# A change to a kernel

A Trainium2 kernel in Tile for eight cores. Each change is traced through the code before it is run; then its result is given, and at the end why.

## The inputs

From the reference program:

~~~python
kernel_name = 'mk_seq_preln_d1_jaxref_r8_c1e600'
_drawn_inputs = setup_float32
def setup_float32(seed: int=0):
    np.random.seed(seed)
    _w = jnp.asarray
    def _L0_attn_setup():
        import jax, jax.numpy as jnp
        import numpy as np
        import math
        N_HEADS = 16
        def _rope_tables(seq_len, head_dim):
            pos = jnp.arange(seq_len, dtype=jnp.float32)
            freqs = jnp.exp(jnp.arange(0, head_dim, 2, dtype=jnp.float32) * (-math.log(10000.0) / head_dim))
            angles = pos[:, None] * freqs[None, :]
            cos_emb = jnp.zeros((seq_len, head_dim), jnp.float32).at[:, 0::2].set(jnp.cos(angles))
            sin_emb = jnp.zeros((seq_len, head_dim), jnp.float32).at[:, 1::2].set(jnp.sin(angles))
            return (cos_emb, sin_emb)
        key = jax.random.key(0)
        ks = jax.random.split(key, 5)
        B, S, D = (2, 256, 128)
        scale = 1.0 / math.sqrt(D)
        return {'x': jax.random.normal(ks[0], (B, S, D), jnp.float32), 'Wq': jax.random.normal(ks[1], (D, D), jnp.float32) * scale, 'Wk': jax.random.normal(ks[2], (D, D), jnp.float32) * scale, 'Wv': jax.random.normal(ks[3], (D, D), jnp.float32) * scale, 'Wo': jax.random.normal(ks[4], (D, D), jnp.float32) * scale}
    _L0_attn_in = _L0_attn_setup()
    def _L0_ffn_setup():
        import jax, jax.numpy as jnp
        import numpy as np
        B, S, H, F, E = (4, 256, 128, 512, 8)
        key = jax.random.key(0)
        ks = jax.random.split(key, 8)
        s = 1.0 / np.sqrt(H)
        sf = 1.0 / np.sqrt(F)
        return {'x': jax.random.normal(ks[0], (B, S, H), jnp.float32), 'wr': jax.random.uniform(ks[1], (H, E), jnp.float32, -s, s), 'br': jax.random.uniform(ks[2], (E,), jnp.float32, -s, s), 'w1': jax.random.uniform(ks[3], (E, H, F), jnp.float32, -s, s), 'b1': jax.random.uniform(ks[4], (E, F), jnp.float32, -s, s), 'w2': jax.random.uniform(ks[5], (E, F, H), jnp.float32, -sf, sf), 'b2': jax.random.uniform(ks[6], (E, H), jnp.float32, -sf, sf)}
    _L0_ffn_in = _L0_ffn_setup()
    _d = {'L0_attn_x': _L0_attn_in['x'], 'L0_attn_Wq': _L0_attn_in['Wq'], 'L0_attn_Wk': _L0_attn_in['Wk'], 'L0_attn_Wv': _L0_attn_in['Wv'], 'L0_attn_Wo': _L0_attn_in['Wo'], 'L0_ffn_wr': _L0_ffn_in['wr'], 'L0_ffn_br': _L0_ffn_in['br'], 'L0_ffn_w1': _L0_ffn_in['w1'], 'L0_ffn_b1': _L0_ffn_in['b1'], 'L0_ffn_w2': _L0_ffn_in['w2'], 'L0_ffn_b2': _L0_ffn_in['b2']}
    _x0 = _d['L0_attn_x']
    _d['L0_attn_x'] = jax.random.normal(jax.random.fold_in(jax.random.key(0), 1), (4, 1024, 128), dtype=_x0.dtype)
    del _x0
    return _d
def setup_float32(seed=0):
    import zlib
    import numpy as np
    out = dict(_drawn_inputs(seed))
    spreads = {}
    factors = {'L0_ffn_b1': 3.119}
    for name, (base, spread) in spreads.items():
        noise = np.random.default_rng([zlib.crc32(name.encode()), seed]).standard_normal(out[name].shape)
        drawn = base * np.exp(spread * noise) if base else spread * noise
        out[name] = jnp.asarray(drawn.astype(out[name].dtype))
    for name, factor in factors.items():
        out[name] = (out[name] * factor).astype(out[name].dtype)
    return out
def setup_inputs():
    return {k: jnp.asarray(v).astype(jnp.bfloat16) for k, v in setup_float32(0).items()}
~~~

## The kernel

This version passes the check below.

~~~python
import math
import ml_dtypes
import numpy as np
import concourse.bass as bass
from concourse import mybir
DT = mybir.dt
A = mybir.AluOpType
AF = mybir.ActivationFunctionType
AX = mybir.AxisListType.X
ENG = mybir.EngineType
BF, F32, F16 = DT.bfloat16, DT.float32, DT.float16
S, D, H, HD, E, F = 1024, 128, 16, 8, 8, 512
EPS = 1e-5
NT = 4
P = "L0_attn_"
G = "L0_ffn_"
def input_shard_spec():
    return {P + "x": (("core_a", "core_b"), None, None)}
def _tables():
    pos = np.arange(S, dtype=np.float64)
    fr = np.exp(np.arange(0, HD, 2, dtype=np.float64) * (-math.log(10000.0) / HD))
    ang = pos[:, None] * fr[None, :]
    t = np.zeros((2, 128, 512), np.float64)
    for half in range(2):
        for q in range(NT):
            tok = half * 512 + np.arange(128) * NT + q
            cols = q * 128 + np.arange(128)
            for j in range(4):
                for i in range(4):
                    t[half, 32 * j + 2 * i, cols] = np.cos(ang[tok, i])
                    t[half, 32 * j + 2 * i + 1, cols] = -np.sin(ang[tok, i])
                t[half, 32 * j + 8, cols] = 1.0
    sel = np.zeros((128, 512), np.float32)
    for h in range(H):
        g, j = divmod(h, 4)
        for r in range(8):
            sel[h * 8 + 2 * (r // 2), g * 128 + 32 * j + r] = 1.0
    ident = np.eye(128, dtype=np.float32)
    cb = np.concatenate([sel, ident], 1).astype(ml_dtypes.bfloat16)
    bcol = np.zeros((128, 1), np.float32)
    for j in range(4):
        bcol[32 * j + 8] = 1.0
    iota = np.tile(np.arange(8, dtype=np.float32)[None], (128, 1))
    cf = np.concatenate([bcol, iota], 1).astype(np.float32)
    return t.astype(np.float16), cb, cf
def kernel(tc, ins, outs):
    nc = tc.nc
    tab_np, cb_np, cf_np = _tables()
    tab_d = nc.inline_tensor(tab_np, name="rope_tab")
    cb_d = nc.inline_tensor(cb_np, name="const_bf")
    cf_d = nc.inline_tensor(cf_np, name="const_f32")
    x_d = ins[P + "x"]
    out = outs[0]
    V = nc.vector
    kp = tc.sbuf_pool(name="keep", bufs=1)
    wp = tc.sbuf_pool(name="work", bufs=2)
    ep = tc.sbuf_pool(name="pexp", bufs=5)
    ppv = tc.psum_pool(name="ppv", bufs=1)
    pms = tc.psum_pool(name="pms", bufs=1)
    with kp as kp, wp as wp, ep as ep, ppv as ppv, pms as pms:
        with tc.manual_schedule(engines={ENG.PE, ENG.Activation, ENG.DVE, ENG.SP}):
            _body(tc, nc, ins, out, x_d, tab_d, cb_d, cf_d, kp, wp, ep, ppv, pms)
def _body(tc, nc, ins, out, x_d, tab_d, cb_d, cf_d, kp, wp, ep, ppv, pms):
    V, T, ACT, PL = nc.vector, nc.tensor, nc.scalar, nc.gpsimd
    psc_cm = tc.psum_pool(name="psc", bufs=2)
    psc = psc_cm.__enter__()
    def view(ap, shape, dt):
        ap = ap[: shape[0], :]
        if dt == BF:
            ap = ap.bitcast(BF)
        ap = ap[:, : int(np.prod(shape[1:]))]
        if len(shape) == 3:
            ap = ap.rearrange("p (a b) -> p a b", b=shape[2])
        return ap
    def ms(shape, dt=F32):
        return view(pms.tile([128, 512], F32, name="ms")[:], shape, dt)
    half = nc.sync.partition_id() % 2
    hs = [half, 1 - half]
    xo = [kp.tile([128, 4, 128], BF, name=f"xo{s}") for s in range(2)]
    tab = [kp.tile([128, 512], F16, name=f"tab{s}") for s in range(2)]
    cb = kp.tile([128, 640], BF, name="cb")
    cf = kp.tile([128, 9], F32, name="cf")
    wq = kp.tile([128, 128], BF, name="wq")
    wk = kp.tile([128, 128], BF, name="wk")
    wv = kp.tile([128, 128], BF, name="wv")
    wo_ = kp.tile([128, 128], BF, name="wo_")
    w1 = kp.tile([128, E, F], BF, name="w1")
    w2 = [kp.tile([128, E, 128], BF, name=f"w2_{c}") for c in range(4)]
    wr = kp.tile([128, E], BF, name="wr")
    br = kp.tile([1, E], BF, name="br")
    b1 = kp.tile([E, F], BF, name="b1")
    b2 = kp.tile([E, 128], BF, name="b2")
    xr = x_d[0].rearrange("(h p q) d -> h p q d", h=2, q=NT)
    sel, ident = cb[:, 0:512], cb[:, 512:640]
    bcol, iota8 = cf[:, 0:1], cf[:, 1:9]
    ACT.dma_start(out=wq[:], in_=ins[P + "Wq"][:, :])
    ACT.dma_start(out=cb[:], in_=cb_d[:, :])
    SP = nc.sync
    SP.dma_start(out=xo[0][:], in_=xr[bass.ds(hs[0], 1)].squeeze(0))
    SP.dma_start(out=wk[:], in_=ins[P + "Wk"][:, :])
    SP.dma_start(out=xo[1][:], in_=xr[bass.ds(hs[1], 1)].squeeze(0))
    SP.dma_start(out=tab[0][:], in_=tab_d[bass.ds(hs[0], 1)].squeeze(0))
    SP.dma_start(out=cf[:], in_=cf_d[:, :])
    SP.dma_start(out=wv[:], in_=ins[P + "Wv"][:, :])
    SP.dma_start(out=tab[1][:], in_=tab_d[bass.ds(hs[1], 1)].squeeze(0))
    SP.dma_start(out=wo_[:], in_=ins[P + "Wo"][:, :])
    SP.dma_start(out=wr[:], in_=ins[G + "wr"][:, :])
    SP.dma_start(out=br[:], in_=ins[G + "br"][:].unsqueeze(0))
    SP.dma_start(out=b1[:], in_=ins[G + "b1"][:, :])
    SP.dma_start(out=b2[:], in_=ins[G + "b2"][:, :])
    SP.dma_start(out=w1[:], in_=ins[G + "w1"][:, :, :].rearrange("e h f -> h e f"))
    w2r = ins[G + "w2"][:, :, :].rearrange("e (c f) h -> c f e h", c=4)
    for c in range(4):
        SP.dma_start(out=w2[c][:], in_=w2r[c])
    epsc = kp.tile([128, 1], F32, name="epsc")
    PL.memset(epsc[:], EPS)
    scr = kp.tile([128, 1], F32, name="scr")
    vsp = [kp.tile([128, 4, H, 9], BF, name=f"vsp{s}") for s in range(2)]
    PL.memset(vsp[0][:], 1.0)
    mhalf = kp.tile([128, 4], F32, name="mhalf")
    PL.memset(mhalf[:], -0.5)
    ones_b = kp.tile([1, 128], BF, name="ones_b")
    PL.memset(ones_b[:], 1.0)
    PL.memset(vsp[1][:], 1.0)
    xnT = [kp.tile([128, 4, 128], BF, name=f"xnT{s}") for s in range(2)]
    ksp = [[kp.tile([128, 512], BF, name=f"ksp{g}{s}") for s in range(2)] for g in range(4)]
    q0 = [kp.tile([128, 128], BF, name=f"q0{g}") for g in range(4)]
    qsp = [None] + [kp.tile([128, 4, 128], BF, name=f"qsp{b}") for b in range(1, 4)]
    wtq = kp.tile([128, 512], BF, name="wtq")
    wtk = kp.tile([128, 512], BF, name="wtk")
    wvT = kp.tile([128, 128], BF, name="wvT")
    woT = kp.tile([128, 128], BF, name="woT")
    ACT.activation(scr[:], epsc[:], AF.Sqrt)
    pw = psc.tile([128, 3, 512], F32, name="sc")
    T.matmul(pw[:, 0, :], lhsT=wq[:], rhs=sel, start=True, stop=True)
    ACT.activation(wtq[:], pw[:, 0, :], AF.Copy)
    pj = psc.tile([128, 3, 512], F32, name="sc")
    T.matmul(pj[:, 0, :], lhsT=wk[:], rhs=sel, start=True, stop=True)
    pre = ppv.tile([128, 512], F32, name="pv")
    def spin0(n, cols):
        for _ in range(n):
            T.matmul(pre[:, 0:cols], lhsT=ident, rhs=sel[:, 0:cols], start=True, stop=True)
    spin0(4, 512)
    class LN:
        pass
    ln = []
    for s in range(2):
        o = LN()
        o.st = kp.tile([128, 4, 6], F32, name=f"st{s}")
        o.m2, o.d2, o.v2, o.rs, o.ve = (kp.tile([128, 4], F32, name=f"{n}{s}") for n in ("m2", "d2", "v2", "rs", "ve"))
        o.xn = [kp.tile([128, 128], BF, name=f"xn{s}{q}") for q in range(4)]
        ln.append(o)
    def bnst(s):
        for q in range(4):
            V.bn_stats(ln[s].st[:, q, :], xo[s][:, q, :])
    def var(s):
        o = ln[s]
        V.tensor_tensor(o.d2[:], o.st[:, :, 1], o.st[:, :, 4], A.subtract)
        V.tensor_tensor(o.v2[:], o.st[:, :, 2], o.st[:, :, 5], A.add)
        V.tensor_tensor(o.d2[:], o.d2[:], o.d2[:], A.mult)
        V.scalar_tensor_tensor(o.v2[:], o.d2[:], 32.0, o.v2[:], A.mult, A.add)
    def mean(s):
        o = ln[s]
        V.tensor_tensor(o.m2[:], o.st[:, :, 1], o.st[:, :, 4], A.add)
        V.tensor_scalar(o.m2[:], o.m2[:], 0.5, None, A.mult)
    def norm(s, q):
        o = ln[s]
        V.tensor_scalar(o.xn[q][:], xo[s][:, q, :], o.m2[:, q : q + 1], o.rs[:, q : q + 1], A.subtract, A.mult)
    bnst(0)
    var(0)
    mean(0)
    ACT.activation(ln[0].ve[:], ln[0].v2[:], AF.Sqrt, scale=1.0 / 128, bias=epsc[:])
    ACT.activation(wtk[:], pj[:, 0, :], AF.Copy)
    ACT.activation(scr[:], epsc[:], AF.Exp)
    def bn1(q):
        V.bn_stats(ln[1].st[:, q, :], xo[1][:, q, :])
    bn1(0)
    V.reciprocal(ln[0].rs[:], ln[0].ve[:])
    pt = ms([128, 4, 128], BF)
    for q in range(4):
        norm(0, q)
        T.transpose(pt[:, q, :], ln[0].xn[q][:], ident)
        spin0(1 if q < 3 else 5, 128)
    bn1(1)
    bn1(2)
    bn1(3)
    V.tensor_copy(xnT[0][:], pt)
    var(1)
    V.tensor_scalar(ln[1].ve[:], ln[1].v2[:], 1.0 / 128, EPS, A.mult, A.add)
    PL.tensor_tensor(ln[1].rs[:], ln[1].ve[:], mhalf[:], A.pow)
    mean(1)
    def kproj(g, s, dst):
        T.matmul(
            dst,
            lhsT=wtk[:, g * 128 : g * 128 + 128],
            rhs=xnT[s][:].rearrange("p q t -> p (q t)"),
            start=True,
            stop=True,
        )
        V.scalar_tensor_tensor(ksp[g][s][:], dst, bcol, tab[s][:], A.add, A.mult)
    def qmm(b, g, dst):
        T.matmul(dst, lhsT=wtq[:, g * 128 : g * 128 + 128], rhs=xnT[0][:, b, :], start=True, stop=True)
    def qblock(b):
        dst = ms([128, 4, 128])
        for g in range(4):
            qmm(b, g, dst[:, g, :])
        V.tensor_tensor(
            qsp[b][:], dst, tab[0][:, b * 128 : b * 128 + 128].unsqueeze(1).to_broadcast([128, 4, 128]), A.mult
        )
    def vproj(s):
        pp = ms([128, 4, 128])
        for q in range(4):
            T.matmul(pp[:, q, :], lhsT=xnT[s][:, q, :], rhs=wvT[:], start=True, stop=True)
        V.tensor_copy(vsp[s][:, :, :, 0:8], pp.rearrange("p q (h r) -> p q h r", r=8))
    def q0rope(g):
        V.tensor_tensor(q0[g][:], pj[:, 2, g * 128 : g * 128 + 128], tab[0][:, 0:128], A.mult)
    def full_ppv():
        return ppv.tile([128, 512], F32, name="pv")
    qmm(0, 0, pj[:, 1, 0:128])
    V.tensor_tensor(q0[0][:], pj[:, 1, 0:128], tab[0][:, 0:128], A.mult)
    kproj(0, 0, pw[:, 0, :])
    for g in range(1, 4):
        qmm(0, g, pj[:, 2, g * 128 : g * 128 + 128])
    q0rope(1)
    kproj(1, 0, full_ppv()[:])
    T.matmul(pj[:, 0, 0:128], lhsT=wv[:], rhs=ident, start=True, stop=True)
    ACT.activation(wvT[:], pj[:, 0, 0:128], AF.Copy)
    for g in range(2, 4):
        q0rope(g)
    def start1():
        for q in range(4):
            norm(1, q)
        kproj(2, 0, ms([128, 512]))
    def start2():
        pt = view(full_ppv()[:], [128, 4, 128], BF)
        for q in range(4):
            T.transpose(pt[:, q, :], ln[1].xn[q][:], ident)
        vproj(0)
        V.tensor_copy(xnT[1][:], pt)
    def wo_t():
        pp = ms([128, 128])
        T.matmul(pp, lhsT=wo_[:], rhs=ident, start=True, stop=True)
        V.tensor_copy(woT[:], pp)
    def qb(b):
        return lambda: qblock(b)
    def kp_(g, s):
        return lambda: kproj(g, s, ms([128, 512]))
    chain = [
        ("M", 0, 1 if f is wo_t else 4, f)
        for f in (
            start1, start2, kp_(3, 0), kp_(0, 1), kp_(1, 1), lambda: vproj(1),
            kp_(2, 1), kp_(3, 1), qb(1), wo_t, qb(2), qb(3),
        )
    ]
    pvt = {}
    ctxq = [kp.tile([128, 128], BF, name=f"ctxq{b}") for b in range(4)]
    def qk(grp, warm=0):
        sc = psc.tile([128, 3, 512], F32, name="sc")
        for _ in range(warm):
            T.matmul(sc[:, 2, :], lhsT=ident, rhs=sel, start=True, stop=True)
        for a in range(4):
            for u, (b, g, m, j) in enumerate(grp):
                q = q0[g][32 * j : 32 * j + 32, :] if b == 0 else qsp[b][32 * j : 32 * j + 32, g, :]
                T.matmul(
                    sc[:, u, a * 128 : a * 128 + 128],
                    lhsT=ksp[g][m][32 * j : 32 * j + 32, a * 128 : a * 128 + 128],
                    rhs=q,
                    start=True,
                    stop=True,
                )
        n = len(grp)
        pe = ep.tile([128, 3, 512], BF, name="pe")
        ACT.activation(pe[:, :n, :], sc[:, :n, :], AF.Exp, scale=1.0 / math.sqrt(HD))
        return pe
    def normctx(b, h0, h1):
        n = h1 - h0
        rc = wp.tile([128, n, 1], F32, name="rc")
        V.reciprocal(rc[:], pvt[b][0][:, h0:h1, 8:9])
        V.tensor_tensor(
            ctxq[b][:, h0 * 8 : h1 * 8].rearrange("p (j r) -> p j r", r=8),
            pvt[b][0][:, h0:h1, 0:8],
            rc[:].to_broadcast([128, n, 8]),
            A.mult,
        )
    def two_runs(full, c0):
        step = 144 - c0
        return full[:, c0 : c0 + 2 * step].rearrange("p (a c) -> p a c", a=2)[:, :, 0:9]
    def pv(unit, pe, u):
        b, g, m, j = unit
        h = 4 * g + j
        first = b not in pvt
        if first:
            full = ppv.tile([128, 512], F32, name="pv")
            pvt[b] = full[:, 0:144].rearrange("p (h r) -> p h r", r=9), full
        for a in range(4):
            T.matmul(
                two_runs(pvt[b][1], 9 * h),
                lhsT=pe[:, u, a * 128 : a * 128 + 128],
                rhs=vsp[m][:, a, h, :].unsqueeze(1).to_broadcast([128, 2, 9]),
                start=first and a == 0,
                stop=m == 1 and a == 3,
                skip_group_check=True,
            )
    x1s = [kp.tile([128, 128], F32, name=f"x1_{b}") for b in range(4)]
    ohs = [kp.tile([128, E], F32, name=f"oh_{b}") for b in range(4)]
    ohTs = [kp.tile([E, 128], BF, name=f"ohT_{b}") for b in range(4)]
    hst = [kp.tile([128, 4, 128], F32, name=f"hst_{b}") for b in range(3)]
    hT = [[kp.tile([128, 2, 128], BF, name=f"hT_{b}{c}") for c in range(2)] for b in range(4)]
    ob = [kp.tile([128, n, 128], BF, name=f"ob{n}{i}") for i, n in enumerate((2, 1, 1))]
    env = {}
    def ctx_t(b, pt):
        T.matmul(pt, lhsT=ctxq[b][:], rhs=ident, start=True, stop=True)
        cT = wp.tile([128, 128], BF, name="cT")
        V.tensor_copy(cT[:], pt)
        env["cT", b] = cT
    def wo(b, py):
        T.matmul(py, lhsT=env["cT", b][:], rhs=woT[:], start=True, stop=True)
        x1 = x1s[b]
        V.tensor_tensor(x1[:], py, xo[0][:, b, :], A.add)
        st2 = wp.tile([128, 6], F32, name="st2")
        mv = wp.tile([128, 2], F32, name="mv")
        V.bn_stats(st2[:], x1[:])
        V.bn_aggr(mv[:], st2[:])
        ve = wp.tile([128, 1], F32, name="ve")
        V.tensor_scalar(ve[:], mv[:, 1:2], EPS, None, A.add)
        r2 = wp.tile([128, 1], F32, name="r2")
        PL.tensor_tensor(r2[:], ve[:], mhalf[:, 0:1], A.pow)
        env["ln", b] = mv, r2
    def ln_post(b):
        mv, r2 = env["ln", b]
        xn2 = wp.tile([128, 128], F32, name="xn2")
        V.tensor_scalar(xn2[:], x1s[b][:], mv[:, 0:1], r2[:], A.subtract, A.mult)
        hi = wp.tile([128, 128], BF, name="hi")
        V.tensor_copy(hi[:], xn2[:])
        lo = wp.tile([128, 128], BF, name="lo")
        V.tensor_tensor(lo[:], xn2[:], hi[:], A.subtract)
        env["hl", b] = hi, lo
    def x_t(b, px, st):
        for i in range(2):
            T.matmul(px[:, i, :], lhsT=env["hl", b][i][:], rhs=ident, start=st, stop=True, skip_group_check=True)
        xT = wp.tile([128, 2, 128], BF, name="xT")
        V.tensor_copy(xT[:], px)
        env["xT", b] = xT
    def router(b, pr, st):
        xT = env["xT", b]
        T.matmul(pr, lhsT=xT[:, 0, :], rhs=wr[:], start=st, stop=False, skip_group_check=True)
        T.matmul(pr, lhsT=xT[:, 1, :], rhs=wr[:], start=False, stop=False, skip_group_check=True)
        T.matmul(pr, lhsT=ones_b[:], rhs=br[:], start=False, stop=True, skip_group_check=True)
        m8 = wp.tile([128, 8], F32, name="m8")
        i8 = wp.tile([128, 8], DT.uint32, name="i8")
        lg = wp.tile([128, E], F32, name="lg")
        V.tensor_copy(lg[:], pr)
        V.max(m8[:], lg[:])
        V.max_index(i8[:], m8[:], lg[:])
        oh = wp.tile([128, E], BF, name="oh")
        V.tensor_scalar(oh[:], iota8, i8[:, 0:1], None, A.is_equal)
        PL.tensor_copy(ohs[b][:], oh[:])
        env["oh", b] = oh
    def oh_t(b, po):
        T.matmul(po, lhsT=env["oh", b][:], rhs=ident, start=True, stop=True)
        V.tensor_copy(ohTs[b][:], po)
    def xm_alloc(b):
        env["xm", b] = [wp.tile([128, 4, 128], BF, name=f"xm{i}") for i in range(2)]
        return env["xm", b]
    def xm_mul(b, i, mask):
        V.tensor_tensor(
            env["xm", b][i][:], mask, env["xT", b][:, 0, :].unsqueeze(1).to_broadcast([128, 4, 128]), A.mult
        )
    def f1mm(b, fc, e, dst):
        if e < E:
            T.matmul(
                dst,
                lhsT=w1[:, e, fc * 128 : fc * 128 + 128],
                rhs=env["xm", b][e // 4][:, e % 4, :],
                start=e == 0,
                stop=False,
            )
        else:
            T.matmul(dst, lhsT=b1[:, fc * 128 : fc * 128 + 128], rhs=ohTs[b][:], start=False, stop=True)
    def masks(b, pm):
        oh = env["oh", b]
        for e in range(E):
            T.transpose(pm[:, e, :], oh[:, e : e + 1].to_broadcast([128, 128]), ident)
        xm_alloc(b)
        for i in range(2):
            xm_mul(b, i, pm[:, 4 * i : 4 * i + 4, :])
    f1 = []
    free = [True]
    def f1_push(b):
        def part(c2, lo, hi):
            def go():
                if lo == 0:
                    env["ph"] = ms([128, 2, 128])
                for k in range(lo, hi):
                    f1mm(b, 2 * c2 + k // 9, k % 9, env["ph"][:, k // 9, :])
                if hi == 18:
                    V.tensor_copy(hst[b][:, 2 * c2 : 2 * c2 + 2, :], env["ph"])
            return go
        for c2 in range(2):
            f1.extend([(k == 2, part(c2, 6 * k, 6 * k + 6)) for k in range(3)])
    def spin(n):
        cur = pvt[max(pvt)][1] if pvt else None
        for _ in range(n):
            if cur is not None:
                T.matmul(
                    cur[:, 144:248], lhsT=ident, rhs=sel[:, 0:104], start=False, stop=False, skip_group_check=True
                )
    def masks_f1(b):
        masks(b, ms([128, 8, 128], BF))
    def oh_f1(b):
        oh_t(b, ms([E, 128]))
        f1_push(b)
    def ffn_chain(b):
        def reg(c0, c1):
            return pvt[b + 1][1][:, c0:c1]
        return [
            ("M", 1, 1, lambda: ctx_t(b, ms([128, 128]))),
            ("M", 1, 1, lambda: wo(b, ms([128, 128]))),
            ("N", 1, 0, lambda: ln_post(b)),
            ("P", 1, 2, lambda: x_t(b, reg(256, 512).rearrange("p (a t) -> p a t", a=2), False)),
            ("P", 1, 0, lambda: router(b, reg(248, 256), False)),
            ("M", 2, 8, lambda: masks_f1(b)),
            ("M", 1, 1, lambda: oh_f1(b)),
        ]
    units = []
    for b in range(4):
        if b == 0:
            order = [(g, m) for m in range(2) for g in range(4)]
        else:
            order = [(g, m) for g in range(4) for m in range(2)]
        units += [(b, g, m, j) for g, m in order for j in range(4)]
    groups = [units[i : i + 3] for i in range(0, len(units), 3)]
    tick = [0]
    def choose():
        tick[0] += 1
        did, n, fns = False, 0, []
        if chain:
            kind, delay, cost, fn = chain[0]
            if tick[0] >= env.get("last", 0) + delay and (kind != "M" or free[0]):
                chain.pop(0)
                fns.append(fn)
                env["last"] = tick[0]
                did = kind == "M"
                n = cost * 128
        if not did and f1:
            free[0], fn = f1.pop(0)
            fns.insert(0, fn)
            n += 683
        return n, fns
    def fill(want=880):
        n, fns = choose()
        spin(-(-(want - n) // 104))
        for fn in fns:
            fn()
    pes = [qk(groups[0])]
    fill()
    pes.append(qk(groups[1], 3))
    fill()
    todo = []
    for i, grp in enumerate(groups):
        if i + 2 < len(groups):
            pes.append(qk(groups[i + 2], 2 if i < 2 else 0))
        todo += [(unit, pes[i], u) for u, unit in enumerate(grp)]
        done = None
        while todo and done is None:
            unit, pe, u = todo.pop(0)
            pv(unit, pe, u)
            if unit[1:] == (3, 1, 3):
                done = unit[0]
        n, fns = choose()
        if i + 2 < len(groups):
            spin(-(-(880 - n) // 104))
        if done is not None:
            normctx(done, 0, 16)
            if done < 3:
                chain += ffn_chain(done)
                env["last"] = tick[0]
        for fn in fns:
            fn()
    print("left", len(f1), len(chain))
    while chain:
        fill(0)
    psc_cm.__exit__(None, None, None)
    with tc.psum_pool(name="pt", bufs=4) as ptl, tc.psum_pool(name="pch", bufs=2) as pch:
        _tail(locals())
def _tail(L):
    class O:
        pass
    o = O()
    o.__dict__.update(L)
    tc, nc, V, T, ACT, PL, SP = o.tc, o.nc, o.V, o.T, o.ACT, o.PL, o.SP
    env, kp, wp, ptl, hT, hst, ohTs, ohs, x1s, ob, w2, b2, ident = (
        o.env, o.kp, o.wp, o.ptl, o.hT, o.hst, o.ohTs, o.ohs, o.x1s, o.ob, o.w2, o.b2, o.ident
    )
    ms = o.ms
    def bank():
        return ptl.tile([128, 512], F32, name="t")[:]
    def cbank(shape, dt=F32):
        return o.view(o.pch.tile([128, 512], F32, name="c")[:], shape, dt)
    def gelu(b, c2, src):
        ACT.activation(hT[b][c2][:], src, AF.Gelu)
    for b in range(2):
        for c2 in range(2):
            gelu(b, c2, hst[b][:, 2 * c2 : 2 * c2 + 2, :])
    def ffn1(b):
        for c2 in range(2):
            ph = cbank([128, 2, 128])
            for c in range(2):
                for e in range(9):
                    o.f1mm(b, 2 * c2 + c, e, ph[:, c, :])
                    if e in (2, 5, 8):
                        yield
            gelu(b, c2, ph)
    pfs = {}
    def select(b, eh):
        pr = wp.tile([128, 4, 128], BF, name=f"prod{eh}")
        pfv = pfs[b][eh].rearrange("p (e h) -> p e h", e=4)
        if eh == 0:
            for e in range(4):
                ACT.activation(pr[:, e, :], pfv[:, e, :], AF.Copy, scale=ohs[b][:, e : e + 1])
        else:
            V.tensor_tensor(pr[:], pfv, ohs[b][:, 4:8].unsqueeze(2).to_broadcast([128, 4, 128]), A.mult)
        env["prod", b, eh] = pr
    def mm2(b):
        pfs[b] = [bank() for _ in range(2)]
        order = [(eh, c) for eh in range(2) for c in range(4)]
        if b == 3:
            order = [(0, 0), (0, 1), (1, 0), (1, 1), (0, 2), (0, 3), (1, 2), (1, 3)]
        for eh, c in order:
            T.matmul(
                pfs[b][eh],
                lhsT=hT[b][c // 2][:, c % 2, :],
                rhs=w2[c][:, 4 * eh : 4 * eh + 4, :].rearrange("p e h -> p (e h)"),
                start=c == 0,
                stop=c == 3,
            )
            if c == 3:
                select(b, eh)
            yield
    def acc2(b):
        po = o.ppv.tile([128, 512], F32, name="pv")[:, 0:128]
        prod = [env["prod", b, eh] for eh in range(2)]
        T.matmul(po, lhsT=ohTs[b][:], rhs=b2[:], start=True, stop=False)
        if b < 3:
            V.tensor_tensor(prod[0][:], prod[0][:], prod[1][:], A.add)
            prod = prod[:1]
        n = 4 * len(prod)
        for e in range(n):
            T.matmul(po, lhsT=ident, rhs=prod[e // 4][:, e % 4, :], start=False, stop=e == n - 1)
        V.tensor_tensor(ob[max(b - 1, 0)][:, b if b < 2 else 0, :], po, x1s[b][:], A.add)
        yield
    def bg():
        while o.f1:
            o.f1.pop(0)[1]()
            yield
        for c2 in range(2):
            gelu(2, c2, hst[2][:, 2 * c2 : 2 * c2 + 2, :])
        yield from mm2(0)
        yield from mm2(1)
        yield from acc2(0)
        yield from mm2(2)
        yield from acc2(1)
    w = bg()
    def more(n):
        for _ in range(n):
            next(w, None)
    more(2)
    o.ctx_t(3, cbank([128, 128]))
    more(2)
    o.wo(3, cbank([128, 128]))
    more(9)
    o.ln_post(3)
    more(1)
    o.x_t(3, cbank([128, 2, 128]), True)
    more(2)
    o.router(3, cbank([128, 8]), True)
    more(4)
    o.masks(3, ms([128, 8, 128], BF))
    more(3)
    o.oh_t(3, cbank([E, 128]))
    for _ in ffn1(3):
        pass
    more(100)
    dst = o.out[:, :, :].flatten().rearrange("(r p q) -> p r q", r=8, p=128)
    ev = [kp.tile([128, 8, n * 128], BF, name=f"ev{i}") for i, n in enumerate((2, 1, 1))]
    def exchange(i):
        n = (2, 1, 1)[i] * 128
        c0 = (0, 256, 384)[i]
        src = ob[i][:].rearrange("p t d -> p (t d)")
        with tc.collective(replica_groups=[list(range(8))], shared_outs=[ev[i][:]], sems=1) as cc:
            (recv,) = cc.sems
            inc = cc.remote_dma_broadcast_einops(ev[i][:], src, remote_sem=recv, repeat="R p f -> S p R f")
            cc.wait_inc(recv, inc if isinstance(inc, int) else 16, acquire=[ev[i][:]])
        SP.dma_start(out=dst[:, :, c0 : c0 + n], in_=ev[i][:])
    exchange(0)
    m3 = mm2(3)
    for _ in range(4):
        next(m3)
    for _ in acc2(2):
        pass
    exchange(1)
    for _ in m3:
        pass
    for _ in acc2(3):
        pass
    exchange(2)
~~~

## The check

Each version is built for the chip and then run in the instruction-level simulator with its race detector on. The run must end, and the outputs must be finite and agree with the reference within bounds. A version can fail by a data race, a semaphore race, a deadlock, NaN or inf, wrong values, a read of memory that it has not written, or a refusal by the build. The simulator fills memory that was never written with NaN and refuses most reads of bytes that still belong to an earlier tile. Tile gives a tile its slot at its first write; tiles of one tag take their slots in the order in which the code first writes them, while other ready work may be reordered; a deadlock over slots is found when the kernel is built.

## Change 1, to the kernel above

~~~diff
--- before.py
+++ after.py
@@ -9,6 +9,7 @@
 AX = mybir.AxisListType.X
 ENG = mybir.EngineType
 BF, F32, F16 = DT.bfloat16, DT.float32, DT.float16
+LIMIT = 0.0
 S, D, H, HD, E, F = 1024, 128, 16, 8, 8, 512
 EPS = 1e-5
 NT = 4
@@ -245,16 +246,96 @@
         return lambda: qblock(b)
     def kp_(g, s):
         return lambda: kproj(g, s, ms([128, 512]))
+    wtg = kp.tile([128, 2, 64], BF, name="wtg")
+    def guard(s):
+        if s == 0:
+            for i, w in enumerate((wtq, wtk)):
+                PL.tensor_copy(
+                    wtg[:, i, :].rearrange("p (h r) -> p h r", r=4),
+                    w[:].rearrange("p (h r) -> p h r", r=32)[:, :, 0:8:2],
+                )
+        dst = ms([128, 512])
+        T.matmul(
+            dst,
+            lhsT=wtg[:].rearrange("p a b -> p (a b)"),
+            rhs=xnT[s][:].rearrange("p q t -> p (q t)"),
+            start=True,
+            stop=True,
+        )
+        V.tensor_reduce(gmax[:, s : s + 1], dst, axis=AX, op=A.max, apply_absolute_value=True)
+    def flag():
+        gm = kp.tile([128, 1], BF, name="gm")
+        gr = kp.tile([1, 128], F32, name="gr")
+        gp = kp.tile([1, 64], F32, name="gp")
+        gb = kp.tile([1, 16], F32, name="gb")
+        g1 = kp.tile([1, 1], F32, name="g1")
+        V.tensor_tensor(gm[:], gmax[:, 0:1], gmax[:, 1:2], A.max)
+        row = ms([1, 128])
+        T.matmul(row, lhsT=gm[:], rhs=ident, start=True, stop=True)
+        V.tensor_copy(gr[:], row)
+        V.tensor_tensor(gp[:], gr[:, 0:64], gr[:, 64:128], A.mult)
+        V.reduce_sum(gb[:], gp[:].rearrange("p (h r) -> p h r", r=4), axis=AX)
+        V.reduce_max(g1[:], gb[:], axis=AX)
+        V.tensor_scalar(unsafe[:], g1[:], LIMIT * math.sqrt(HD), None, A.is_gt)
+    def slow(nlast):
+        nm = len(groups) - nlast
+        V.memset(spread[:], 0.0)
+        for b in range(4):
+            for g in range(4):
+                qa = q0[g][:] if b == 0 else qsp[b][:, g, :]
+                for j in range(4):
+                    r = slice(32 * j, 32 * j + 32)
+                    sc = psc.tile([128, 3, 512], F32, name="sc")
+                    for m in range(2):
+                        T.matmul(sc[:, m, :], lhsT=qa[r, :], rhs=ksp[g][m][r, :], start=True, stop=True)
+                    mx = wp.tile([128, 1], F32, name="mx")
+                    V.reduce_max(mx[:], sc[:, 0:2, :].rearrange("p a b -> p (a b)"), axis=AX)
+                    c = g * 128 + 32 * j + 8
+                    V.tensor_scalar(spread[:, c : c + 1], mx[:], -1.0, None, A.mult)
+                pm = ms([128, 128])
+                T.matmul(pm, lhsT=spread[:, g * 128 : g * 128 + 128], rhs=ident, start=True, stop=True)
+                V.tensor_tensor(qa, qa, pm, A.add)
+        bank = pvt[3]
+        for b in range(4):
+            pvt[b] = bank
+        seen = set()
+        redo = [list(l) for l in f1_done]
+        for i in range(nm):
+            pe = qk(groups[i], pe=pslow[i % 2])
+            for u, unit in enumerate(groups[i]):
+                b = unit[0]
+                pv(unit, pe, u, first=b not in seen)
+                seen.add(b)
+                if unit[1:] == (3, 1, 3):
+                    normctx(b, 0, 16)
+                    steps = [
+                        lambda: ctx_t(b, ms([128, 128])),
+                        lambda: wo(b, ms([128, 128])),
+                        lambda: ln_post(b),
+                        lambda: x_t(b, ms([128, 2, 128]), True),
+                        lambda: router(b, ms([128, E]), True),
+                        lambda: masks(b, ms([128, 8, 128], BF)),
+                        lambda: oh_t(b, ms([E, 128])),
+                    ]
+                    for fn in steps[: len(steps) - (len(chain) if b == 2 else 0)] + redo[b]:
+                        fn()
+        for i in range(nm, len(groups)):
+            qk(groups[i], pe=pes[i])
     chain = [
         ("M", 0, 1 if f is wo_t else 4, f)
         for f in (
             start1, start2, kp_(3, 0), kp_(0, 1), kp_(1, 1), lambda: vproj(1),
             kp_(2, 1), kp_(3, 1), qb(1), wo_t, qb(2), qb(3),
+            lambda: guard(0), lambda: guard(1), flag,
         )
     ]
+    gmax = kp.tile([128, 2], F32, name="gmax")
+    unsafe = kp.tile([1, 1], DT.int32, name="unsafe")
+    spread = kp.tile([128, 512], BF, name="spread")
+    pslow = [kp.tile([128, 3, 512], BF, name=f"pslow{i}") for i in range(2)]
     pvt = {}
     ctxq = [kp.tile([128, 128], BF, name=f"ctxq{b}") for b in range(4)]
-    def qk(grp, warm=0):
+    def qk(grp, warm=0, pe=None):
         sc = psc.tile([128, 3, 512], F32, name="sc")
         for _ in range(warm):
             T.matmul(sc[:, 2, :], lhsT=ident, rhs=sel, start=True, stop=True)
@@ -269,7 +350,8 @@
                     stop=True,
                 )
         n = len(grp)
-        pe = ep.tile([128, 3, 512], BF, name="pe")
+        if pe is None:
+            pe = ep.tile([128, 3, 512], BF, name="pe")
         ACT.activation(pe[:, :n, :], sc[:, :n, :], AF.Exp, scale=1.0 / math.sqrt(HD))
         return pe
     def normctx(b, h0, h1):
@@ -285,11 +367,11 @@
     def two_runs(full, c0):
         step = 144 - c0
         return full[:, c0 : c0 + 2 * step].rearrange("p (a c) -> p a c", a=2)[:, :, 0:9]
-    def pv(unit, pe, u):
+    def pv(unit, pe, u, first=None):
         b, g, m, j = unit
         h = 4 * g + j
-        first = b not in pvt
-        if first:
+        if first is None and b not in pvt:
+            first = True
             full = ppv.tile([128, 512], F32, name="pv")
             pvt[b] = full[:, 0:144].rearrange("p (h r) -> p h r", r=9), full
         for a in range(4):
@@ -297,7 +379,7 @@
                 two_runs(pvt[b][1], 9 * h),
                 lhsT=pe[:, u, a * 128 : a * 128 + 128],
                 rhs=vsp[m][:, a, h, :].unsqueeze(1).to_broadcast([128, 2, 9]),
-                start=first and a == 0,
+                start=bool(first) and a == 0,
                 stop=m == 1 and a == 3,
                 skip_group_check=True,
             )
@@ -308,37 +390,41 @@
     hT = [[kp.tile([128, 2, 128], BF, name=f"hT_{b}{c}") for c in range(2)] for b in range(4)]
     ob = [kp.tile([128, n, 128], BF, name=f"ob{n}{i}") for i, n in enumerate((2, 1, 1))]
     env = {}
+    def held(name, b, shape, dt):
+        if (name, b) not in env:
+            env[name, b] = kp.tile(shape, dt, name=f"{name}h_{b}")
+        return env[name, b]
     def ctx_t(b, pt):
         T.matmul(pt, lhsT=ctxq[b][:], rhs=ident, start=True, stop=True)
-        cT = wp.tile([128, 128], BF, name="cT")
+        cT = held("cT", b, [128, 128], BF)
         V.tensor_copy(cT[:], pt)
         env["cT", b] = cT
     def wo(b, py):
         T.matmul(py, lhsT=env["cT", b][:], rhs=woT[:], start=True, stop=True)
         x1 = x1s[b]
         V.tensor_tensor(x1[:], py, xo[0][:, b, :], A.add)
-        st2 = wp.tile([128, 6], F32, name="st2")
-        mv = wp.tile([128, 2], F32, name="mv")
+        st2 = held("st2", b, [128, 6], F32)
+        mv = held("mv", b, [128, 2], F32)
         V.bn_stats(st2[:], x1[:])
         V.bn_aggr(mv[:], st2[:])
-        ve = wp.tile([128, 1], F32, name="ve")
+        ve = held("ve", b, [128, 1], F32)
         V.tensor_scalar(ve[:], mv[:, 1:2], EPS, None, A.add)
-        r2 = wp.tile([128, 1], F32, name="r2")
+        r2 = held("r2", b, [128, 1], F32)
         PL.tensor_tensor(r2[:], ve[:], mhalf[:, 0:1], A.pow)
         env["ln", b] = mv, r2
     def ln_post(b):
         mv, r2 = env["ln", b]
-        xn2 = wp.tile([128, 128], F32, name="xn2")
+        xn2 = held("xn2", b, [128, 128], F32)
         V.tensor_scalar(xn2[:], x1s[b][:], mv[:, 0:1], r2[:], A.subtract, A.mult)
-        hi = wp.tile([128, 128], BF, name="hi")
+        hi = held("hi", b, [128, 128], BF)
         V.tensor_copy(hi[:], xn2[:])
-        lo = wp.tile([128, 128], BF, name="lo")
+        lo = held("lo", b, [128, 128], BF)
         V.tensor_tensor(lo[:], xn2[:], hi[:], A.subtract)
         env["hl", b] = hi, lo
     def x_t(b, px, st):
         for i in range(2):
             T.matmul(px[:, i, :], lhsT=env["hl", b][i][:], rhs=ident, start=st, stop=True, skip_group_check=True)
-        xT = wp.tile([128, 2, 128], BF, name="xT")
+        xT = held("xT", b, [128, 2, 128], BF)
         V.tensor_copy(xT[:], px)
         env["xT", b] = xT
     def router(b, pr, st):
@@ -346,22 +432,21 @@
         T.matmul(pr, lhsT=xT[:, 0, :], rhs=wr[:], start=st, stop=False, skip_group_check=True)
         T.matmul(pr, lhsT=xT[:, 1, :], rhs=wr[:], start=False, stop=False, skip_group_check=True)
         T.matmul(pr, lhsT=ones_b[:], rhs=br[:], start=False, stop=True, skip_group_check=True)
-        m8 = wp.tile([128, 8], F32, name="m8")
-        i8 = wp.tile([128, 8], DT.uint32, name="i8")
-        lg = wp.tile([128, E], F32, name="lg")
+        m8 = held("m8", b, [128, 8], F32)
+        i8 = held("i8", b, [128, 8], DT.uint32)
+        lg = held("lg", b, [128, E], F32)
         V.tensor_copy(lg[:], pr)
         V.max(m8[:], lg[:])
         V.max_index(i8[:], m8[:], lg[:])
-        oh = wp.tile([128, E], BF, name="oh")
+        oh = held("oh", b, [128, E], BF)
         V.tensor_scalar(oh[:], iota8, i8[:, 0:1], None, A.is_equal)
         PL.tensor_copy(ohs[b][:], oh[:])
         env["oh", b] = oh
     def oh_t(b, po):
         T.matmul(po, lhsT=env["oh", b][:], rhs=ident, start=True, stop=True)
         V.tensor_copy(ohTs[b][:], po)
-    def xm_alloc(b):
-        env["xm", b] = [wp.tile([128, 4, 128], BF, name=f"xm{i}") for i in range(2)]
-        return env["xm", b]
+    for b in range(4):
+        env["xm", b] = [kp.tile([128, 4, 128], BF, name=f"xm{b}{i}") for i in range(2)]
     def xm_mul(b, i, mask):
         V.tensor_tensor(
             env["xm", b][i][:], mask, env["xT", b][:, 0, :].unsqueeze(1).to_broadcast([128, 4, 128]), A.mult
@@ -381,14 +466,15 @@
         oh = env["oh", b]
         for e in range(E):
             T.transpose(pm[:, e, :], oh[:, e : e + 1].to_broadcast([128, 128]), ident)
-        xm_alloc(b)
         for i in range(2):
             xm_mul(b, i, pm[:, 4 * i : 4 * i + 4, :])
     f1 = []
+    f1_done = [[], [], []]
     free = [True]
     def f1_push(b):
         def part(c2, lo, hi):
             def go():
+                f1_done[b].append(go)
                 if lo == 0:
                     env["ph"] = ms([128, 2, 128])
                 for k in range(lo, hi):
@@ -458,6 +544,13 @@
     fill()
     todo = []
     for i, grp in enumerate(groups):
+        if i == len(groups) - 2:
+            while not free[0]:
+                fill(0)
+            assert not todo
+            reg = nc.values_load(unsafe[0:1, 0:1], engines=[ENG.PE, ENG.Activation, ENG.DVE, ENG.Pool], min_val=0, max_val=1)
+            with tc.If(reg != 0):
+                slow(2)
         if i + 2 < len(groups):
             pes.append(qk(groups[i + 2], 2 if i < 2 else 0))
         todo += [(unit, pes[i], u) for u, unit in enumerate(grp)]
@@ -477,7 +570,6 @@
                 env["last"] = tick[0]
         for fn in fns:
             fn()
-    print("left", len(f1), len(chain))
     while chain:
         fill(0)
     psc_cm.__exit__(None, None, None)
~~~

### Trace

1. Hunks in order.
 - `LIMIT = 0.0`: a new constant.
 - `guard`, `flag`, `slow`: they write `wtg`, `gmax`, `gm`, `gr`, `gp`, `gb`, `g1`, `unsafe`, `spread`, `pslow`; use tags "ms", "sc", "mx", "rc"; rewrite `q0` and `qsp`.
 - `chain`: 12 entries become 15.
 - `qk(pe=None)`: the caller may supply the destination.
 - `pv(first=None)`: the start flag may come from the caller.
 - `held`: work tiles become one keep tile per block.
 - `xm`: four pairs in `kp`.
 - `f1_done`: records the feed-forward parts already run.
 - Main loop: at `len(groups) - 2`, a register load and `tc.If(reg != 0)` around `slow(2)`.
 - The print is removed.

2. Which branch runs? `wtg` takes columns `0:8:2` of each 32-column head: 16 heads by 4 = 64 columns for each of q and k. `guard` gives a [128,512] fp32 product, exactly one bank, and an absolute maximum per row. `flag` turns `gm` into a row, multiplies q maxima by k maxima and adds four per head. Nonzero inputs make this positive, so `A.is_gt` against `0.0 * sqrt(8)` gives 1. The slow branch is therefore taken and must itself be correct.

3. Are the guard operands legal and written? `PL.tensor_copy` reads and writes SBUF only. `wtq` and `wtk` were written by ACT before the chain starts; `xnT[1]` by `start2`, entry 2, while the guards are entries 13 and 14. `gmax` columns 0 and 1 are both written before `flag`. `gr` halves lie on one partition, so no quadrants differ. The reductions write fp32, and PSUM reductions have one PSUM input. The names `gmax`, `unsafe`, `spread` are assigned before any closure is called.

4. How do three more entries move the schedule? There are 128 units, hence 43 groups, the last of two units. Two fills give ticks 1 and 2, so group i has tick i+3. Entries 13, 14, 15 fall at i=10, 11, 12. Block 0 ends at unit 31, i=10, so its chain starts at i=13: `ctx_t` 13, `wo` 14, `ln_post` 15, `x_t` 16, `router` 17, masks 19, `oh_f1` 20. `pvt[1]` exists from i=11, before `x_t` needs it.

5. Next blocks. f1(0) takes i=21, 22, 23, and `free` becomes true at 23. Block 1 ended at i=21; its `ctx_t` is at 24, `wo` at 25, then three entries beside the last f1(0) parts at 26 to 28, masks at 30, one-hot transpose at 31. Block 2 ends at unit 95, i=31: `ctx_t` 32, `wo` 33, then 34 to 36 beside f1(1) parts, parts alone at 37 to 39, masks 40. At i=41 `free[0]` is true, `f1` is empty and `chain` holds only `oh_f1(2)`. `pvt[2]` is still not replaced when needed, and `x_t(2)` uses `pvt[3]`, which exists from i=32.

6. Does `slow` redo exactly what was done? `steps[: 7 - len(chain)]` keeps six for block 2, through `masks`; the seventh runs normally afterwards. `redo` copies each list before `go` appends again, so the iteration cannot grow. Blocks 0 and 1 have six parts each, block 2 none. Every redone part with `lo == 0` takes a new `env["ph"]`. No half-filled `ph` survives the branch, because `while not free[0]` guards it.

7. Is `todo` empty at the assertion? Unit 95 closes group 31, and iterations 32 to 40 each drain their list. `pes` already has indices 0 to 42, since i=40 appended 42. `pes[41]` and `pes[42]` are live among five slots, and `slow` rewrites both through `qk(..., pe=pes[i])`. The printed condition holds.

8. Is the maximum shift right? Row 32j+8 of `ksp` is (0+1)*1.0 = 1, from `bcol` and the table. The same q row is 0, since `sel` fills only rows 0 to 7. `spread[:, c]` with c = g*128+32j+8 becomes, after the identity matmul, row 32j+8 of `pm`, with one token per column. Adding it gives q·k − max for every key. First trip: b=0, g=0, j=0, c=8; last: b=3, g=3, j=3, c=488. bf16 rounding of the maximum is one factor per token and head, so it cancels in `normctx`. Other columns of `spread` were cleared. The last five units use the shifted q too, matching the redone 27 units of block 3.

9. PSUM in the max loop. Each `sc` has two fp32 [128,512] outputs in separate banks, with one row tile each. Heads j and j+1 use the two slots; j+2 reuses a slot only after `reduce_max` reads it. So different row tiles never share a bank in flight, which is the case the Trainium skill's PSUM page says collides. `pm` has its own bank, and the DVE add has one PSUM input and one SBUF input.

10. The shared accumulation bank. All four `pvt` entries become `pvt[3]`. `pv(..., first=b not in seen)` never allocates, because `first` is not None. Trip i=0 starts block 0 with start true at unit 0. In i=10, unit 31 triggers `normctx(0)` and its chain, then unit 32 starts block 1 in that bank; Tile tracks this overwrite after read. `start` clears bits for the whole bank and quadrants, as the skill's PSUM page says, and no other group is then open there, because redone `x_t` and `router` use "ms" with `st` true. The redo of block 3 covers units 96 to 122; the main loop adds 123 to 127 with `first` None, `bool(None)` false, accumulating correctly.

11. Can cleared bits hurt columns 144 to 512 afterwards? `spin` writes 144:248 as unread junk. `x_t(2)` and `router(2)` finished at i=35 and 36, and their results are in SBUF. Nothing later needs a partial sum there. `two_runs` at h=15 gives runs 135 and 144, inside the bank.

12. Stale tiles across the branch? `cT`, `hi`, `lo`, `xT`, `oh` and the rest now come from `kp`, distinct per block, as does `xm`; redoing block 0 cannot hit a slot owned by block 2. `xm_alloc` has no remaining caller in the tail, which calls `o.masks`. Tiles first written inside the branch (`mx`, `rc`, `sc`, "ms", `spread`, `pslow`) are also last read there. Keep growth is around 20 KiB in a small kernel, so no sum is needed.

13. Engines in the branch. `slow` emits PE, ACT, DVE and Pool work; those four are the listed engines, and no SP instruction or collective is inside. How the builder handles SP around the branch, `values_load`, and the balance of semaphores is not printed; no fault follows from the printed lines. Both paths leave `q0`, `qsp`, the bank and `pes` written.

14. Numbers. `ohs`, `x1s`, `hst` are all rewritten from the shifted softmax, which equals the unshifted one apart from bf16 rounding; only near ties in routing could move. The riskiest access is the rewritten `pes[41]` and `pes[42]` with the reused `pvt[3]` bank; `qk(groups[i], pe=pes[i])` and `first=b not in seen` close it. The forecast is a pass, with residual doubt on the conditional under the manual schedule.

Verdict before the run: it passes the check (chance of passing: 70 in 100).

### Result

The version passed the check.

## Why change 1 passed

A near version deadlocked:

~~~text
concourse.bass_interp.DeadlockException: Deadlock detected!
Tile oh_0_290 (needed by I-1062, InstTensorCopy from kernel.py::443) is waiting for a slot of tag 'oh_0' (without tag= or offset=, a tile's tag is its name) of pool 'keep' (bufs=1); all of that tag's slots are held by oh_0_1060.
Tile oh_1_291 (needed by I-1497, InstTensorCopy from kernel.py::443) is waiting for a slot of tag 'oh_1' (without tag= or offset=, a tile's tag is its name) of pool 'keep' (bufs=1); all of that tag's slots are held by oh_1_1495.
[cut]
~~~

From that version to this one:

~~~diff
--- before.py
+++ after.py
@@ -393,5 +393,5 @@
     def held(name, b, shape, dt):
         if (name, b) not in env:
-            env[name, b] = kp.tile(shape, dt, name=f"{name}_{b}")
+            env[name, b] = kp.tile(shape, dt, name=f"{name}h_{b}")
         return env[name, b]
     def ctx_t(b, pt):
~~~

The place that could most easily have broken is the move of the router's one-hot tile from `wp` to the keep pool. That pool already holds `ohs`, named `f"oh_{b}"`.

The near version's `held` used `name=f"{name}_{b}"`, so `held("oh", b, [128, E], BF)` also became `oh_0`. The message states the rule: without `tag=` or `offset=`, a tile's tag is its name, and `keep` has `bufs=1`.

`V.tensor_scalar(oh[:], iota8, ...)` wrote the new tile first and took the slot (`oh_0_1060`). Then `PL.tensor_copy(ohs[b][:], oh[:])` (I-1062) needed that slot for `oh_0_290` while reading the tile that held it. That copy is itself a reader that must finish before release, and `masks` and `oh_t` read the tile later still. Block 1 repeats this with `oh_1`; the message is cut after it.

Here `name=f"{name}h_{b}"` gives `ohh_0`, which matches no other printed name. In the original kernel the tile was `oh` in pool `work`, a different name and pool.

The forced branch also holds: `redo` copies the completed parts, `steps` drops the pending `oh_t(2)`, and `first=b not in seen` restarts each block in the shared bank.

The trace in hindsight. The forecast was right. Steps 6, 8 and 10 close the branch's main risks, and the trace's counts recount: 43 groups, six parts for blocks 0 and 1, 27 redone units of block 3.

Step 12 gets lifetimes right but never compares the new names with `oh_{b}`, the collision the near run exposed.

False details: step 12's "around 20 KiB" is 24,242 bytes per partition, about 23.7 KiB, of new keep tiles before padding. Step 14's "`hst` are all rewritten" fails for `hst[2]`, filled only after the branch; `ohs[3]` and `x1s[3]` also come later.

Step 13 rested on unprinted builder behaviour. The pass settles for the checker that the conditional builds under the manual schedule and runs; the chip is not run.

To carry over. When work tiles move into a pool with `bufs=1` under generated names, expand each name and compare it with every existing name in that pool. In one SBUF or PSUM pool, and without `tag=` or `offset=`, two live tiles with one name and `bufs=1` have one slot between them, and an instruction that reads one while first writing the other cannot proceed.
